# A change to a kernel

A Trainium2 kernel in raw Bass. Each change is traced through the code before it is run; then its result is given, and at the end why.

## The inputs

From the reference program:

~~~python
kernel_name = 'mk_adaln_d1_jaxref_r8_7fcaa9'
~~~

The reference program's inputs, by name, type and shape:

~~~text
L0_attn_x: float32 [8, 256, 256]
L0_attn_W_qkv: float32 [8192, 256]
L0_attn_W_z: float32 [4096, 256]
L0_attn_W_b: float32 [32, 256]
L0_attn_W_a: float32 [32, 256]
L0_attn_conv_w: float32 [8192, 4]
L0_attn_dt_bias: float32 [32]
L0_attn_A_log: float32 [32]
L0_attn_norm_w: float32 [128]
L0_attn_W_out: float32 [256, 4096]
L0_ffn_w_gate: float32 [256, 1024]
L0_ffn_w_up: float32 [256, 1024]
L0_ffn_w_down: float32 [1024, 256]
L0_c: float32 [8, 256]
L0_wmod: float32 [256, 1536]
~~~

## The kernel

This version passes the check below. Parts that the changes do not touch are left out, as marked.

~~~python
from contextlib import ExitStack
import concourse.bass as bass
from concourse import mybir
ALU = mybir.AluOpType
ACT = mybir.ActivationFunctionType
AXX = mybir.AxisListType.X
F32 = mybir.dt.float32
F16 = mybir.dt.float16
P = 128
B, T, C = 8, 256, 256
NK, PV = 16, 2
NV = NK * PV
# ... lines 13 to 15 left out
BG = 2
NB = B // BG
TL = BG * T // P
# ... lines 19 to 28 left out
def adaln_deltanet_ffn(nc, x, wqkv, wz, wout, nw, wba, dtb, alog, wgate, wup, wdown, cT, wmod, out):
    with ExitStack() as ctx:
# ... lines 31 to 117 left out
        osc = sb("osc", [P, 4, TL, PV])
# ... lines 119 to 133 left out
        f_c3 = sb("f_c3", [P, FF // 4], F16)
# ... lines 135 to 140 stand in the diff
            return S[name]
# ... lines 142 to 149 left out
        def _(sp):
            sp.dma_start(cT_sb[:], cT).then_inc(sig("setup_dma"), 16)
            sp.dma_start(wmod_sb[:], wmod).then_inc(sig("setup_dma"), 16)
            sp.dma_start(rows[0:1, 0:NV], dtb).then_inc(sig("setup_dma"), 16)
            sp.dma_start(rows[0:1, NV:2 * NV], alog).then_inc(sig("setup_dma"), 16)
# ... lines 155 to 171 stand in the diff
                with sp.Fori(0, NK - 1) as kh:
                    load_qkv(bp * NK + kh + 1, kh + 1)
                    load_zo(bp * NK + kh, kh)
                load_zo(bp * NK + (NK - 1), NK - 1)
# ... lines 176 to 181 stand in the diff
                n[0] += 1
# ... lines 183 to 229 left out
                gp.tensor_tensor(rstd[:], ve[:], mhalf[:, 0:TL], ALU.pow).then_inc(sig("ln_rstd"), 1)
# ... lines 231 to 256 stand in the diff
                pool.wait_ge(cnt, j * 5 + 1)
                gp.tensor_tensor(osc[:, 1], osc[:, 0], qn, ALU.mult).then_inc(cnt, 1)
                pool.wait_ge(cnt, j * 5 + 2)
                gp.tensor_tensor(osc[:, 2], osc[:, 1], eps[:, 1, 0:U].rearrange("p (t v) -> p t v", v=PV), ALU.add).then_inc(cnt, 1)
                pool.wait_ge(cnt, j * 5 + 3)
                gp.tensor_tensor(osc[:, 0], osc[:, 2], mhalf[:, 0:U].rearrange("p (t v) -> p t v", v=PV),
                                 ALU.pow).then_inc(cnt, 1)
                pool.wait_ge(cnt, j * 5 + 4)
                gp.tensor_tensor(osc[:, 3], osc[:, 0], qn, ALU.mult).then_inc(cnt, 1)
            with pool.Fori(0, NB) as bp:
                layernorm_rstd(bp * 2)
                decay_and_squares(bp * NK)
                with pool.Fori(bp * NK, bp * NK + NK - 1) as j:
                    head(j, j + 1)
                head(bp * NK + (NK - 1), None)
                layernorm_rstd(bp * 2 + 1)
        @block.tensor
        def _(pe):
# ... lines 275 to 299 left out
            def transpose_h(n):
                pe.wait_ge(sig("xn_ready"), n * TL + TL)
                for k in range(CK):
                    for t in range(TL):
# ... lines 304 to 310 stand in the diff
                                start=(k == 0), stop=(k == CK - 1))
# ... lines 312 to 318 left out
                    ins = m(bank_y[g][:], zero16[:, 0:P], zero16[:])
# ... lines 320 to 327 stand in the diff
                    m(grid(bank_p[g][:]), ident16[:], neg16[:].unsqueeze(1).broadcast_to([P, GU, P]),
                      start=False).then_inc(sig("decay_ps"), 1)
            def project(J, i):
                if i == 0:
                    pe.wait_ge(sig("wq_dma"), J * 16 + 16)
# ... lines 333 to 339 stand in the diff
                ins.then_inc(sig("proj_ps"), 1)
# ... lines 341 to 347 stand in the diff
                        ins = m(bank_p[i][:, c * 256:c * 256 + 256], hT[:, k, t * P:t * P + P], wz_sb[:, k, :],
# ... lines 349 to 362 stand in the diff
                ins.then_inc(sig("kt_ps"), 1)
                for p_, bk in enumerate((bank_a[1], bank_b[1])):
                    for t in range(TL):
                        ins = nc.tensor.transpose(bk[:, t * P:t * P + P], ccf[:, 2 + p_, t * P:t * P + P], ident[:])
                    ins.then_inc(sig("vt_ps"), 1)
# ... lines 368 to 372 left out
                for t in range(TL):
# ... lines 374 to 387 stand in the diff
                        ins = m(bank_a[g][:, i * P:i * P + P], units(f_hi, g)[:, i, :], ident16[:])
                    ins.then_inc(sig("f_ps"), 1)
                if J is not None:
                    decay(J, j)
                for l in range(6):
                    for g in range(BG):
                        c0 = j * 12 + 2 * l + g
# ... lines 395 to 401 stand in the diff
                    if J is not None and l < 4:
# ... lines 403 to 407 left out
                    for g in range(BG):
                        c0 = j * 12 + 2 * l + g
# ... lines 410 to 418 stand in the diff
                        ins.then_inc(sig("xt_ps"), 1)
                        for i in range(GU):
# ... lines 421 to 427 stand in the diff
                        m(o_, units(a_hi, g)[:, i, :], xi, stop=False)
                        m(o_, units(a_lo, g)[:, i, :], xi, start=False, stop=False)
# ... lines 430 to 436 stand in the diff
                    ins.then_inc(sig("t_ps"), 1)
                for g in range(BG):
                    pe.wait_ge(sig("t_ready"), j * 2 + g + 1)
                    for p_ in range(PV):
                        ins = m(bank_a[g][:, p_ * P:p_ * P + P], tt[:, GU * g + p_, :], v[:, CH * g, p_, :])
# ... lines 442 to 453 stand in the diff
                    pe.wait_ge(sig("s_ready"), j * 2 + g + 1)
                    t1 = (CH * g + 1) * P
# ... lines 456 to 462 stand in the diff
                for g in range(BG):
                    pe.wait_ge(sig("u1_ready"), j * 2 + g + 1)
                    for p_ in range(PV):
# ... lines 466 to 479 stand in the diff
                                start=False, stop=False)
                ins.then_inc(sig("y_sum"), 1)
            def ffn(bp):
# ... lines 483 to 491 stand in the diff
                                ins = m(bk[hf][:], hT[:, k, t * P:t * P + P], w_[:, k, hf * 512:hf * 512 + 512],
                                        start=(k == 0), stop=(k == CK - 1))
                    ins.then_inc(sig("gu_ps"), 1)
                    pe.wait_ge(sig("f_s_ready"), n_ * 4 + 4)
                    for hf in range(2):
                        for i in range(4):
                            c_ = (hf * 4 + i) * P
# ... lines 499 to 506 stand in the diff
            with pe.Fori(0, NB) as bp:
                pe.wait_ge(sig("gates_ready"), 2 * B)
                pe.wait_ge(sig("dtb_ready"), 1)
# ... lines 510 to 518 stand in the diff
                    project(bp * NK, i)
                with pe.Fori(bp * NK, bp * NK + NK - 1) as j:
                    head(j, j + 1)
                head(bp * NK + (NK - 1), None)
# ... lines 523 to 525 left out
        def _(act):
# ... lines 527 to 534 left out
            A(dtb_b[:], bank[2][:, 0:NV], ACT.Copy).then_inc(sig("dtb_ready"), 1)
# ... lines 536 to 542 stand in the diff
                          bias=modc[:, k * 6 + which, g:g + 1]).then_inc(sig("hT_ready"), 1)
            def beta_decay(bp):
                act.wait_ge(sig("ba_neg"), bp * 2 + 2)
                A(ba_t[:, 0], ba_t[:, 1], ACT.Exp).then_inc(sig("ba_exp"), 1)
                A(ba_t[:, 2], ba[:, :, 0:NV], ACT.Exp, scale=-1.0).then_inc(sig("ba_exp"), 1)
# ... lines 548 to 591 stand in the diff
                for l in range(6):
                    if J is not None and l < 4:
# ... lines 594 to 596 left out
                    for g in range(BG):
                        c0 = j * 12 + 2 * l + g
                        act.wait_ge(sig("x_ps"), c0 + 1)
# ... lines 600 to 635 stand in the diff
                    act.wait_ge(sig("goT_ps"), j * 2 + g + 1)
                    act.wait_ge(sig("oss_ready"), j * 2 + g + 1)
                    A(units(goT, g), grid(bank_a[g][:]), ACT.Copy).then_inc(sig("goT_ready"), 1)
            def ffn(bp):
# ... lines 640 to 654 stand in the diff
                h_rows(bp * 2, 0)
                beta_decay(bp)
                decay_exp(bp * NK)
                for i in range(4):
                    tap_last(bp * NK, i)
                with act.Fori(bp * NK, bp * NK + NK - 1) as j:
                    head(j, j + 1)
# ... lines 662 to 668 stand in the diff
            dve.wait_ge(sig("same_ps"), 1)
# ... lines 670 to 710 left out
            def layernorm(n, src, bp, x2_count):
# ... lines 712 to 728 stand in the diff
            def beta_decay(bp):
# ... lines 730 to 753 left out
                V.tensor_tensor(cols[:, BSUF], cols[:, BSUF], cols[:, BETA], ALU.mult).then_inc(sig("cols_ready"), 1)
# ... lines 755 to 766 stand in the diff
                                    gc[:, GU * g:GU * g + GU].unsqueeze(2).broadcast_to([P, GU, P]),
                                    ALU.mult).then_inc(sig("g_le_ready"), 1)
            def conv(J, i):
                src = bank_p[i % 2][:].rearrange("p (g t) -> p g t", g=BG)
# ... lines 771 to 777 stand in the diff
                dve.wait_ge(sig("z_tanh"), j * 2 + i + 1)
                V.scalar_tensor_tensor(zg[:, 2 * i:2 * i + 2].rearrange("p t v d -> p (t v d)"),
# ... lines 780 to 821 stand in the diff
                    V.tensor_tensor(units(inv, g), grid(bank_a[g][:]), mask[:, 0, :].unsqueeze(1).broadcast_to([P, GU, P]),
                                    ALU.mult).then_inc(sig("x1_ready"), 1)
# ... lines 824 to 830 stand in the diff
                        c0 = j * 12 + 2 * l + g
                        dve.wait_ge(sig("y_ps"), c0 + 1)
# ... lines 833 to 835 left out
                    if J is not None and l < 4:
                        conv(J, l)
# ... lines 838 to 847 stand in the diff
                    dve.wait_ge(sig("u0_ready"), j * 2 + g + 1)
                    V.tensor_tensor(us[:, g], u0[:, g],
# ... lines 850 to 874 stand in the diff
                                               ALU.mult, ALU.mult).then_inc(sig("go_ready"), 1)
            def residual(bp):
                for g in range(BG):
                    gx = gates[:, bass.ds(bp * BG + g, 1), 0].rearrange("p a c -> p (a c)")
# ... lines 879 to 886 stand in the diff
                    V.tensor_tensor(x2[:, t], x2[:, t], xs[:, t], ALU.add).then_inc(sig("x2_ready"), 1)
            def ffn(bp):
                for t in range(TL):
                    n_ = bp * TL + t
                    for hf in range(2):
                        dve.wait_ge(sig("f_tanh"), n_ * 2 + hf + 1)
                        fs = f_th[:, hf * 512:hf * 512 + 512]
# ... lines 894 to 903 stand in the diff
# ... lines 904 to 906 left out
                    dve.wait_ge(sig("f_cmp"), n_ * 3 + 3)
# ... lines 908 to 915 left out
                    dve.wait_ge(sig("f_part"), n_ * 4 + 4)
                    V.tensor_tensor(w[:, 1, 0], w[:, 0, 0], c03, ALU.add).then_inc(sig("f_wins"), 1)
                    V.tensor_tensor(w[:, 1, 1], w[:, 0, 1], c01, ALU.subtract).then_inc(sig("f_wins"), 1)
# ... lines 919 to 935 stand in the diff
                beta_decay(bp)
                decay_rhs(bp * NK, 0)
                for i in range(4):
                    conv(bp * NK, i)
                with dve.Fori(0, NK - 1) as kh:
                    head(bp * NK + kh, bp * NK + kh + 1, kh)
                head(bp * NK + (NK - 1), None, NK - 1)
# ... lines 943 to 946 left out
def kernel(**inputs):
# ... lines 948 to 951 left out
    qd = NK * P
# ... lines 953 to 956 left out
    for h in range(NK):
# ... lines 958 to 964 left out
    arrays = {
        "x": a["attn_x"].reshape(B * T, C),
        "wqkv": np.stack(heads),
        "wz": np.stack([rows128(a["attn_W_z"][h * PV * P:(h + 1) * PV * P].T) for h in range(NK)]),
        "wout": np.ascontiguousarray(a["attn_W_out"].T.reshape(NK, PV, P, C).transpose(0, 2, 1, 3)),
# ... lines 970 to 986 left out
~~~

## The check

Each version is built for the chip and then run in the instruction-level simulator with its race detector on. The run must end, and the outputs must be finite and agree with the reference within bounds. A version can fail by a data race, a semaphore race, a deadlock, NaN or inf, wrong values, a read of memory that it has not written, or a refusal by the build. The simulator fills memory that was never written with NaN and refuses most reads of bytes that still belong to an earlier tile.

## Change 1, to the kernel above

~~~diff
--- before.py
+++ after.py
@@ -135,6 +135,13 @@
         f_w = sb("f_w", [P, 2, 4, FF // 4], F16)
         yo = sb("yo", [P, C])
         S = {}
+        FREE = ("a_ready", "ahi_ready", "alo_ready", "ck_ready", "conv_step", "decay_beta", "decay_ps",
+            "down_ps", "f_h_ready", "f_ready", "f_sT_ps", "f_silu", "goT_ready", "go_ready",
+            "hT_ready", "h_ps", "kt_ps", "o0_ps", "o0_ready", "o1_ps", "o1_ready",
+            "osc_ready", "osq_ready", "out_dma", "pt_ready", "q_copied", "qs_ps", "qs_ready",
+            "r_ready", "rn_ready", "s_ps", "sq_ready", "ss_ps", "t_ps", "u0_ps",
+            "u1_ps", "us_ready", "vt_ps", "wo_ready", "x2_ready", "x_ready", "xnT_ps",
+            "xt_ready", "y_sum", "yo_mul", "yo_ready", "z_gate", "z_ps")
         def sig(name):
             if name not in S:
                 S[name] = sem(name)
@@ -155,17 +162,17 @@
             sp.dma_start(nw_sb[:], nw).then_inc(sig("setup_dma"), 16)
             sp.dma_start(wba_sb[:], wba).then_inc(sig("setup_dma"), 16)
             with sp.Fori(0, NB) as bp:
-                sp.wait_ge(sig("x2_ready"), bp * TL)
+                sp.wait_ge(sig("x2_ready"), bp * TL + 1)
                 sp.dma_start(xs[:], x_t[bass.ds(bp, 1)].rearrange("a p t c -> p (a t) c")).then_inc(sig("x_dma"), 16)
                 def load_qkv(j, kh):
-                    sp.wait_ge(sig("conv_step"), j * 12)
+                    sp.wait_ge(sig("conv_step"), j * 12 + 1)
                     src = wqkv[kh] if isinstance(kh, int) else wqkv[bass.ds(kh, 1)].rearrange("a p n -> p (a n)")
                     sp.dma_start(wq_sb[:], src).then_inc(sig("wq_dma"), 16)
                 def load_zo(j, kh):
-                    sp.wait_ge(sig("z_ps"), j * 2)
+                    sp.wait_ge(sig("z_ps"), j * 2 + 1)
                     s1 = wz[kh] if isinstance(kh, int) else wz[bass.ds(kh, 1)].rearrange("a p k n -> p (a k) n")
                     sp.dma_start(wz_sb[:], s1).then_inc(sig("wz_dma"), 16)
-                    sp.wait_ge(sig("wo_ready"), j)
+                    sp.wait_ge(sig("wo_ready"), j + 1)
                     s2 = wout[kh] if isinstance(kh, int) else wout[bass.ds(kh, 1)].rearrange("a p k n -> p (a k) n")
                     sp.dma_start(wo_sb[:], s2).then_inc(sig("wo_dma"), 16)
                 load_qkv(bp * NK, 0)
@@ -176,6 +183,8 @@
         @block.gpsimd
         def _(pool):
             gp = nc.gpsimd
+            for name in FREE:
+                pool.sem_inc(sig(name), 1)
             cst = sig("pool_const")
             n = [0]
             def done(ins):
@@ -231,26 +240,26 @@
             def decay_and_squares(J):
                 for g in range(BG):
                     pool.wait_ge(sig("decay_exp"), J * 2 + g + 1)
-                    pool.wait_ge(sig("a_ready"), J * 2)
-                    pool.wait_ge(sig("pt_ready"), J * 2)
+                    pool.wait_ge(sig("a_ready"), J * 2 + 1)
+                    pool.wait_ge(sig("pt_ready"), J * 2 + 1)
                     gp.tensor_tensor(units(e_b, g)[:, :, 1:P + 1], units(e_raw, g),
                                      cg[:, 0].rearrange("p t v -> p (t v)")[:, GU * g:GU * g + GU].unsqueeze(2)
                                      .broadcast_to([P, GU, P]), ALU.mult).then_inc(sig("decay_beta"), 1)
-                pool.wait_ge(sig("conv_step"), J * 12 + 6)
-                pool.wait_ge(sig("ss_ps"), J)
+                pool.wait_ge(sig("conv_step"), J * 12 + 6 + 1)
+                pool.wait_ge(sig("ss_ps"), J + 1)
                 kq = cc[:, 0:2].rearrange("p b g t -> p b (g t)")
                 gp.tensor_tensor(sq[:], kq, kq, ALU.mult).then_inc(sig("sq_ready"), 1)
             def head(j, J):
                 pool.wait_ge(sig("ss_max"), j + 1)
-                pool.wait_ge(sig("osc_ready"), j * 5)
-                pool.wait_ge(sig("qs_ps"), j * 2)
-                pool.wait_ge(sig("conv_step"), j * 12 + 6)
+                pool.wait_ge(sig("osc_ready"), j * 5 + 1)
+                pool.wait_ge(sig("qs_ps"), j * 2 + 1)
+                pool.wait_ge(sig("conv_step"), j * 12 + 6 + 1)
                 gp.tensor_tensor(rn[:], n2[:], mhalf[:, 0:2 * TL], ALU.pow).then_inc(sig("rn_ready"), 1)
                 gp.tensor_copy(qT[:], cc[:, 1].rearrange("p g t -> p (g t)")).then_inc(sig("q_copied"), 1)
                 if J is not None:
                     decay_and_squares(J)
                 pool.wait_ge(sig("oss_ready"), j * 2 + 2)
-                pool.wait_ge(sig("go_ready"), j * 8)
+                pool.wait_ge(sig("go_ready"), j * 8 + 1)
                 qn = rn[:, TL:2 * TL].unsqueeze(2).broadcast_to([P, TL, PV])
                 cnt = sig("osc_ready")
                 gp.tensor_tensor(osc[:, 0], oss[:], qn, ALU.mult).then_inc(cnt, 1)
@@ -304,7 +313,7 @@
                         ins = nc.tensor.transpose(bank_p[k][:, t * P:t * P + P], xn[:, t, k * P:k * P + P], ident[:])
                     ins.then_inc(sig("xnT_ps"), 1)
             def beta_decay(bp):
-                pe.wait_ge(sig("hT_ready"), bp * 8 + 4)
+                pe.wait_ge(sig("hT_ready"), bp * 8 + 4 + 1)
                 for t in range(TL):
                     for k in range(CK):
                         ins = m(bank[4][:, t * 2 * NV:(t + 1) * 2 * NV], hT[:, k, t * P:t * P + P], wba_sb[:, k, :],
@@ -320,8 +329,8 @@
             def decay(J, zprev):
                 for g in range(BG):
                     if zprev is not None:
-                        pe.wait_ge(sig("z_gate"), zprev * 2)
-                        pe.wait_ge(sig("o0_ready"), zprev * 2)
+                        pe.wait_ge(sig("z_gate"), zprev * 2 + 1)
+                        pe.wait_ge(sig("o0_ready"), zprev * 2 + 1)
                     pe.wait_ge(sig("g_le_ready"), J * 2 + g + 1)
                     rhs = units(g_le, g).rearrange("p u s -> p (u s)")
                     m(bank_p[g][:], gt[:], rhs, stop=False)
@@ -333,7 +342,7 @@
                 if i < 2:
                     pe.wait_ge(sig("decay_exp"), J * 2 + i + 1)
                 else:
-                    pe.wait_ge(sig("conv_step"), J * 12 + 3 * (i - 1))
+                    pe.wait_ge(sig("conv_step"), J * 12 + 3 * (i - 1) + 1)
                 for k in range(CK):
                     ins = m(bank_p[i % 2][:], wq_sb[:, k * NQ + i * P:k * NQ + i * P + P], hT[:, k, :],
                             start=(k == 0), stop=(k == CK - 1))
@@ -341,7 +350,7 @@
             def z_part(j, J, i):
                 if i == 0:
                     pe.wait_ge(sig("wz_dma"), j * 16 + 16)
-                pe.wait_ge(sig("conv_step"), (J if J is not None else j) * 12 + (9 if i == 0 else 12))
+                pe.wait_ge(sig("conv_step"), (J if J is not None else j) * 12 + (9 if i == 0 else 12) + 1)
                 for c in range(2):
                     t = 2 * i + c
                     for k in range(CK):
@@ -349,14 +358,14 @@
                                 start=(k == 0), stop=(k == CK - 1))
                 ins.then_inc(sig("z_ps"), 1)
             def head(j, J):
-                pe.wait_ge(sig("qs_ready"), j * 4)
-                pe.wait_ge(sig("sq_ready"), j + 1)
+                pe.wait_ge(sig("qs_ready"), j * 4 + 1)
+                pe.wait_ge(sig("sq_ready"), j + 1 + 1)
                 for b in range(2):
                     for t in range(TL):
                         ins = m(bank_b[0][:, b * TL + t:b * TL + t + 1], sq[:, b, t * P:t * P + P], ones[:, 0:1])
                 ins.then_inc(sig("ss_ps"), 1)
-                pe.wait_ge(sig("conv_step"), j * 12 + 12)
-                pe.wait_ge(sig("goT_ready"), j * 2)
+                pe.wait_ge(sig("conv_step"), j * 12 + 12 + 1)
+                pe.wait_ge(sig("goT_ready"), j * 2 + 1)
                 ccf = cc[:].rearrange("p b g t -> p b (g t)")
                 for t in range(TL):
                     ins = nc.tensor.transpose(bank_a[0][:, t * P:t * P + P], ccf[:, 0, t * P:t * P + P], ident[:])
@@ -374,14 +383,14 @@
                     ks_ = knT[:, t * P:t * P + P]
                     ins = m(bank_a[0][:, t * P:t * P + P], ks_, ks_)
                 ins.then_inc(sig("kk_ps"), 1)
-                pe.wait_ge(sig("q_copied"), j + 1)
+                pe.wait_ge(sig("q_copied"), j + 1 + 1)
                 for t in range(TL):
                     ins = m(bank_b[0][:, t * P:t * P + P], knT[:, t * P:t * P + P], qT[:, t * P:t * P + P])
                 ins.then_inc(sig("qk_ps"), 1)
                 for g in range(BG):
-                    pe.wait_ge(sig("f_ready"), j * 2 + g + 1)
+                    pe.wait_ge(sig("f_ready"), j * 2 + g + 1 + 1)
                     if g == 0:
-                        pe.wait_ge(sig("a_ready"), j * 2 + 2)
+                        pe.wait_ge(sig("a_ready"), j * 2 + 2 + 1)
                     else:
                         pe.wait_ge(sig("v_ready"), j * 2 + 2)
                     for i in range(GU):
@@ -395,7 +404,7 @@
                         if l == 0:
                             pe.wait_ge(sig("x1_ready"), j * 2 + g + 1)
                         else:
-                            pe.wait_ge(sig("x_ready"), c0 - 1)
+                            pe.wait_ge(sig("x_ready"), c0 - 1 + 1)
                         for i in range(GU):
                             ins = m(bank_a[g][:, i * P:i * P + P], units(f_hi, g)[:, i, :], units(inv, g)[:, i, :])
                         ins.then_inc(sig("y_ps"), 1)
@@ -410,9 +419,9 @@
                         if l == 0:
                             pe.wait_ge(sig("xt1_ready"), j * 2 + g + 1)
                             if g == 0:
-                                pe.wait_ge(sig("pt_ready"), j * 2 + 2)
+                                pe.wait_ge(sig("pt_ready"), j * 2 + 2 + 1)
                         else:
-                            pe.wait_ge(sig("xt_ready"), c0 - 1)
+                            pe.wait_ge(sig("xt_ready"), c0 - 1 + 1)
                         pe.wait_ge(sig("ym_ready"), c0 + 1)
                         for i in range(GU):
                             ins = m(bank_b[g][:, i * P:i * P + P], units(ym, g)[:, i, :], units(invT, g)[:, i, :])
@@ -421,7 +430,7 @@
                             ins = m(bank_a[g][:, i * P:i * P + P], units(invT, g)[:, i, :], units(ym, g)[:, i, :])
                         ins.then_inc(sig("x_ps"), 1)
                 for g in range(BG):
-                    pe.wait_ge(sig("x_ready"), j * 12 + 11 + g)
+                    pe.wait_ge(sig("x_ready"), j * 12 + 11 + g + 1)
                     for i in range(GU):
                         o_ = bank_a[g][:, i * P:i * P + P]
                         xi = units(inv, g)[:, i, :]
@@ -430,7 +439,7 @@
                         ins = m(o_, ident16[:], xi, start=False)
                     ins.then_inc(sig("h_ps"), 1)
                 for g in range(BG):
-                    pe.wait_ge(sig("xt_ready"), j * 12 + 11 + g)
+                    pe.wait_ge(sig("xt_ready"), j * 12 + 11 + g + 1)
                     pe.wait_ge(sig("h_ready"), j * 2 + g + 1)
                     for i in range(GU):
                         ins = m(bank_b[g][:, i * P:i * P + P], units(ym, g)[:, i, :], units(invT, g)[:, i, :])
@@ -442,12 +451,12 @@
                     ins.then_inc(sig("u0_ps"), 1)
                 for g in range(BG):
                     pe.wait_ge(sig("u0_ready"), j * 2 + g + 1)
-                    pe.wait_ge(sig("z_gate"), j * 2 + 2)
+                    pe.wait_ge(sig("z_gate"), j * 2 + 2 + 1)
                     for p_ in range(PV):
                         ins = m(bank_p[g][:, p_ * P:p_ * P + P], pt[:, GU * g + p_, :], u0[:, g, p_, :])
                     ins.then_inc(sig("o0_ps"), 1)
                 for g in range(BG):
-                    pe.wait_ge(sig("us_ready"), j * 2 + g + 1)
+                    pe.wait_ge(sig("us_ready"), j * 2 + g + 1 + 1)
                     m(bank_a[g][:, 256:512], kn[:, CH * g, :],
                       us[:, g].rearrange("p v d -> p (v d)")).then_inc(sig("s_ps"), 1)
                 for g in range(BG):
@@ -456,7 +465,7 @@
                     m(bank_b[g][:, 0:256], knT[:, t1:t1 + P], st[:, g])
                     m(bank_b[g][:, 256:512], qT[:, t1:t1 + P], st[:, g]).then_inc(sig("qs_ps"), 1)
                 for g in range(BG):
-                    pe.wait_ge(sig("r_ready"), j * 4 + 2 * g + 2)
+                    pe.wait_ge(sig("r_ready"), j * 4 + 2 * g + 2 + 1)
                     for p_ in range(PV):
                         ins = m(bank_a[g][:, 256 + p_ * P:256 + p_ * P + P], tt[:, GU * g + PV + p_, :], rr[:, g, p_, :])
                     ins.then_inc(sig("u1_ps"), 1)
@@ -466,14 +475,14 @@
                         ins = m(bank_a[g][:, p_ * P:p_ * P + P], pt[:, GU * g + PV + p_, :], u1[:, g, p_, :])
                     ins.then_inc(sig("o1_ps"), 1)
                 for g in range(BG):
-                    pe.wait_ge(sig("go_ready"), j * 8 + 4 * g + 4)
+                    pe.wait_ge(sig("go_ready"), j * 8 + 4 * g + 4 + 1)
                     for i in range(GU):
                         ins = nc.tensor.transpose(bank_a[g][:, i * P:i * P + P], go[:, CH * g + i // PV, i % PV, :],
                                                   ident[:])
                     ins.then_inc(sig("goT_ps"), 1)
-                pe.wait_ge(sig("wo_ready"), j + 1)
-                for g in range(BG):
-                    pe.wait_ge(sig("goT_ready"), j * 2 + g + 1)
+                pe.wait_ge(sig("wo_ready"), j + 1 + 1)
+                for g in range(BG):
+                    pe.wait_ge(sig("goT_ready"), j * 2 + g + 1 + 1)
                     for i in range(GU):
                         c_ = i // PV
                         ins = m(bank_y[g][:, c_ * C:c_ * C + C], goT[:, GU * g + i, :], wo_n[:, i % PV, :],
@@ -483,9 +492,9 @@
                 for t in range(TL):
                     n_ = bp * TL + t
                     if t == 0:
-                        pe.wait_ge(sig("hT_ready"), bp * 8 + 8)
+                        pe.wait_ge(sig("hT_ready"), bp * 8 + 8 + 1)
                         pe.wait_ge(sig("ffn_w_dma"), 48)
-                    pe.wait_ge(sig("f_h_ready"), n_ * 2)
+                    pe.wait_ge(sig("f_h_ready"), n_ * 2 + 1)
                     for w_, bk in ((wg_sb, (bank[2], bank[3])), (wu_sb, (bank[4], bank[5]))):
                         for hf in range(2):
                             for k in range(CK):
@@ -499,8 +508,8 @@
                             ins = nc.tensor.transpose(bank[6 + hf][:, i * P:i * P + P], f_s[:, c_:c_ + P], ident[:])
                         ins.then_inc(sig("f_sT_ps"), 1)
                     pe.wait_ge(sig("f_sT_ready"), n_ * 2 + 2)
-                    pe.wait_ge(sig("x2_ready"), bp * TL + TL)
-                    pe.wait_ge(sig("yo_mul"), n_)
+                    pe.wait_ge(sig("x2_ready"), bp * TL + TL + 1)
+                    pe.wait_ge(sig("yo_mul"), n_ + 1)
                     for i in range(FF // P):
                         ins = m(bank[0][:, 0:C], f_sT[:, i, :], wd_sb[:, i, :], start=(i == 0), stop=(i == FF // P - 1))
                     ins.then_inc(sig("down_ps"), 1)
@@ -510,9 +519,9 @@
                 pe.wait_ge(sig("expA_ready"), 1)
                 pe.wait_ge(sig("modT_ready"), 1)
                 pe.wait_ge(sig("same_ready"), len(LEVELS))
-                pe.wait_ge(sig("f_h_ready"), bp * TL * 2)
+                pe.wait_ge(sig("f_h_ready"), bp * TL * 2 + 1)
                 transpose_h(bp * 2)
-                pe.wait_ge(sig("yo_mul"), bp * TL)
+                pe.wait_ge(sig("yo_mul"), bp * TL + 1)
                 beta_decay(bp)
                 decay(bp * NK, None)
                 for i in range(4):
@@ -536,7 +545,7 @@
             def h_rows(n, which):
                 act.wait_ge(sig("modc_ready"), n + 1)
                 for k in range(CK):
-                    act.wait_ge(sig("xnT_ps"), n * 2 + k + 1)
+                    act.wait_ge(sig("xnT_ps"), n * 2 + k + 1 + 1)
                     for g in range(BG):
                         A(hT[:, k, g * T:g * T + T], bank_p[k][:, g * T:g * T + T], ACT.Identity,
                           scale=modc[:, k * 6 + which + 1, g:g + 1],
@@ -548,44 +557,44 @@
                 act.wait_ge(sig("ba_exp"), bp * 2 + 1)
                 A(ba_t[:, 1], ba_t[:, 0], ACT.Ln, bias=1.0).then_inc(sig("ba_ln"), 1)
                 act.wait_ge(sig("cum_ps"), bp + 1)
-                act.wait_ge(sig("ck_ready"), bp * NK)
+                act.wait_ge(sig("ck_ready"), bp * NK + 1)
                 cum = bank[5][:, 0:3 * P].rearrange("p (k t h) -> p k t h", k=3, t=TL)
                 A(cols[:, EG:EG + 3], cum, ACT.Exp).then_inc(sig("cum_exp"), 1)
             def decay_exp(J):
                 for g in range(BG):
-                    act.wait_ge(sig("decay_ps"), J * 2 + g + 1)
-                    act.wait_ge(sig("decay_beta"), J * 2)
+                    act.wait_ge(sig("decay_ps"), J * 2 + g + 1 + 1)
+                    act.wait_ge(sig("decay_beta"), J * 2 + 1)
                     A(units(e_raw, g), grid(bank_p[g][:]), ACT.Exp).then_inc(sig("decay_exp"), 1)
             def tap_last(J, i):
                 act.wait_ge(sig("proj_ps"), J * 4 + i + 1)
                 if i == 0:
-                    act.wait_ge(sig("kt_ps"), J)
-                    act.wait_ge(sig("sq_ready"), J)
+                    act.wait_ge(sig("kt_ps"), J + 1)
+                    act.wait_ge(sig("sq_ready"), J + 1)
                 elif i == 1:
-                    act.wait_ge(sig("q_copied"), J)
+                    act.wait_ge(sig("q_copied"), J + 1)
                 else:
-                    act.wait_ge(sig("vt_ps"), J * 2)
+                    act.wait_ge(sig("vt_ps"), J * 2 + 1)
                 A(cc[:, i].rearrange("p g t -> p (g t)"), bank_p[i % 2][:], ACT.Copy,
                   scale=wconv[:, i, 3:4]).then_inc(sig("tap_last"), 1)
             def z_tanh(j, i):
-                act.wait_ge(sig("z_ps"), j * 2 + i + 1)
-                act.wait_ge(sig("z_gate"), j * 2)
+                act.wait_ge(sig("z_ps"), j * 2 + i + 1 + 1)
+                act.wait_ge(sig("z_gate"), j * 2 + 1)
                 A(zth[:, 2 * i:2 * i + 2].rearrange("p t d -> p (t d)"), bank_p[i][:], ACT.Tanh,
                   scale=0.5).then_inc(sig("z_tanh"), 1)
             def head(j, J):
-                act.wait_ge(sig("u0_ps"), j * 2)
-                act.wait_ge(sig("r_ready"), j * 4)
+                act.wait_ge(sig("u0_ps"), j * 2 + 1)
+                act.wait_ge(sig("r_ready"), j * 4 + 1)
                 for p_, bk in enumerate((bank_a[1], bank_b[1])):
-                    act.wait_ge(sig("vt_ps"), j * 2 + p_ + 1)
+                    act.wait_ge(sig("vt_ps"), j * 2 + p_ + 1 + 1)
                     A(v[:, :, p_, :], grid(bk[:]), ACT.Copy).then_inc(sig("v_ready"), 1)
                 act.wait_ge(sig("knT_ps"), j + 1)
-                act.wait_ge(sig("qs_ps"), j * 2)
+                act.wait_ge(sig("qs_ps"), j * 2 + 1)
                 A(knT[:], bank_b[0][:], ACT.Copy).then_inc(sig("knT_ready"), 1)
                 for g in range(BG):
-                    act.wait_ge(sig("a_ready"), j * 2 + g + 1)
-                    act.wait_ge(sig("h_ps"), j * 2)
-                    act.wait_ge(sig("f_ready"), j * 2)
-                    act.wait_ge(sig("alo_ready"), j * 2)
+                    act.wait_ge(sig("a_ready"), j * 2 + g + 1 + 1)
+                    act.wait_ge(sig("h_ps"), j * 2 + 1)
+                    act.wait_ge(sig("f_ready"), j * 2 + 1)
+                    act.wait_ge(sig("alo_ready"), j * 2 + 1)
                     A(units(a_hi, g), units(at, g), ACT.Copy).then_inc(sig("ahi_ready"), 1)
                 if J is not None:
                     decay_exp(J)
@@ -600,36 +609,36 @@
                         A(units(inv, g), grid(bank_a[g][:]), ACT.Copy).then_inc(sig("x_ready"), 1)
                         A(units(invT, g), grid(bank_b[g][:]), ACT.Copy).then_inc(sig("xt_ready"), 1)
                 for g in range(BG):
-                    act.wait_ge(sig("t_ps"), j * 2 + g + 1)
-                    act.wait_ge(sig("u1_ps"), j * 2)
+                    act.wait_ge(sig("t_ps"), j * 2 + g + 1 + 1)
+                    act.wait_ge(sig("u1_ps"), j * 2 + 1)
                     A(units(tt, g), grid(bank_b[g][:]), ACT.Copy).then_inc(sig("t_ready"), 1)
                 for g in range(BG):
-                    act.wait_ge(sig("u0_ps"), j * 2 + g + 1)
-                    act.wait_ge(sig("o0_ps"), j * 2)
+                    act.wait_ge(sig("u0_ps"), j * 2 + g + 1 + 1)
+                    act.wait_ge(sig("o0_ps"), j * 2 + 1)
                     A(u0[:, g].rearrange("p v d -> p (v d)"), bank_a[g][:, 0:256], ACT.Copy).then_inc(sig("u0_ready"), 1)
                 for g in range(BG):
-                    act.wait_ge(sig("s_ps"), j * 2 + g + 1)
-                    act.wait_ge(sig("qs_ps"), j * 2)
+                    act.wait_ge(sig("s_ps"), j * 2 + g + 1 + 1)
+                    act.wait_ge(sig("qs_ps"), j * 2 + 1)
                     A(st[:, g], bank_a[g][:, 256:512], ACT.Copy).then_inc(sig("s_ready"), 1)
                 for g in range(BG):
-                    act.wait_ge(sig("o0_ps"), j * 2 + g + 1)
-                    act.wait_ge(sig("go_ready"), j * 8)
+                    act.wait_ge(sig("o0_ps"), j * 2 + g + 1 + 1)
+                    act.wait_ge(sig("go_ready"), j * 8 + 1)
                     A(o[:, CH * g].rearrange("p v d -> p (v d)"), bank_p[g][:, 0:256], ACT.Copy).then_inc(sig("o0_ready"), 1)
                 for g in range(BG):
-                    act.wait_ge(sig("qs_ps"), j * 2 + g + 1)
-                    act.wait_ge(sig("r_ready"), j * 4 + 2 * g + 2)
-                    act.wait_ge(sig("o1_ready"), j * 2)
+                    act.wait_ge(sig("qs_ps"), j * 2 + g + 1 + 1)
+                    act.wait_ge(sig("r_ready"), j * 4 + 2 * g + 2 + 1)
+                    act.wait_ge(sig("o1_ready"), j * 2 + 1)
                     for p_ in range(PV):
                         A(qs[:, g, p_], bank_b[g][:, 256 + p_ * P:256 + p_ * P + P], ACT.Copy,
                           scale=ck[:, EG, CH * g + 1, p_:p_ + 1]).then_inc(sig("qs_ready"), 1)
                 for g in range(BG):
-                    act.wait_ge(sig("u1_ps"), j * 2 + g + 1)
-                    act.wait_ge(sig("o1_ps"), j * 2)
+                    act.wait_ge(sig("u1_ps"), j * 2 + g + 1 + 1)
+                    act.wait_ge(sig("o1_ps"), j * 2 + 1)
                     A(u1[:, g].rearrange("p v d -> p (v d)"), bank_a[g][:, 256:512], ACT.Copy).then_inc(sig("u1_ready"), 1)
                 for g in range(BG):
-                    act.wait_ge(sig("o1_ready"), j * 2 + g + 1)
-                    act.wait_ge(sig("o0_ready"), j * 2 + g + 1)
-                    act.wait_ge(sig("y_sum"), j)
+                    act.wait_ge(sig("o1_ready"), j * 2 + g + 1 + 1)
+                    act.wait_ge(sig("o0_ready"), j * 2 + g + 1 + 1)
+                    act.wait_ge(sig("y_sum"), j + 1)
                     A(units(osq, g), o[:, CH * g:CH * g + CH].rearrange("p t v d -> p (t v) d"),
                       ACT.Square).then_inc(sig("osq_ready"), 1)
                 for g in range(BG):
@@ -640,15 +649,15 @@
                 for t in range(TL):
                     n_ = bp * TL + t
                     act.wait_ge(sig("gu_ps"), n_ + 1)
-                    act.wait_ge(sig("f_silu"), n_ * 2)
+                    act.wait_ge(sig("f_silu"), n_ * 2 + 1)
                     for hf in range(2):
                         A(f_th[:, hf * 512:hf * 512 + 512], bank[2 + hf][:], ACT.Tanh,
                           scale=0.5).then_inc(sig("f_tanh"), 1)
-                    act.wait_ge(sig("down_ps"), n_)
+                    act.wait_ge(sig("down_ps"), n_ + 1)
                     for hf in range(2):
-                        act.wait_ge(sig("f_sT_ps"), n_ * 2 + hf + 1)
+                        act.wait_ge(sig("f_sT_ps"), n_ * 2 + hf + 1 + 1)
                         A(f_sT[:, 4 * hf:4 * hf + 4], grid(bank[6 + hf][:]), ACT.Copy).then_inc(sig("f_sT_ready"), 1)
-                    act.wait_ge(sig("yo_ready"), n_ + 1)
+                    act.wait_ge(sig("yo_ready"), n_ + 1 + 1)
                     act.dma_start(out_t[bass.ds(bp, 1)].rearrange("a t p c -> p (a t) c")[:, t, :],
                                   yo[:]).then_inc(sig("out_dma"), 16)
             with act.Fori(0, NB) as bp:
@@ -662,7 +671,7 @@
                 head(bp * NK + (NK - 1), None)
                 h_rows(bp * 2 + 1, 3)
                 ffn(bp)
-            act.wait_ge(sig("out_dma"), NB * TL * 16)
+            act.wait_ge(sig("out_dma"), NB * TL * 16 + 1)
         @block.vector
         def _(dve):
             V = nc.vector
@@ -712,17 +721,17 @@
                 if x2_count is None:
                     dve.wait_ge(sig("x_dma"), bp * 16 + 16)
                 else:
-                    dve.wait_ge(sig("x2_ready"), x2_count)
+                    dve.wait_ge(sig("x2_ready"), x2_count + 1)
                 for t in range(TL):
                     V.bn_stats(stats[:, t, :], src[:, t, :]).then_inc(sig("ln_stats"), 1)
                 dve.wait_ge(sig("ln_stats"), n * TL + TL)
-                dve.wait_ge(sig("hT_ready"), n * 4)
+                dve.wait_ge(sig("hT_ready"), n * 4 + 1)
                 V.tensor_scalar(modc[:], modT[:, :, bass.ds(bp * BG, BG)], 1.0, None,
                                 ALU.mult).then_inc(sig("modc_ready"), 1)
                 for t in range(TL):
                     V.bn_aggr(mv[:, t, :], stats[:, t, :]).then_inc(sig("ln_aggr"), 1)
                 dve.wait_ge(sig("ln_rstd"), n + 1)
-                dve.wait_ge(sig("xnT_ps"), n * 2)
+                dve.wait_ge(sig("xnT_ps"), n * 2 + 1)
                 for t in range(TL):
                     V.tensor_scalar(xn[:, t, :], src[:, t, :], mv[:, t, 0:1], rstd[:, t:t + 1], ALU.subtract,
                                     ALU.mult).then_inc(sig("xn_ready"), 1)
@@ -755,12 +764,12 @@
                 dve.wait_ge(sig("cols_ready"), bp * 2 + 2)
                 dve.wait_ge(sig("g_ready"), bp + 1)
             def decay_rhs(J, kh):
-                dve.wait_ge(sig("decay_beta"), J * 2)
+                dve.wait_ge(sig("decay_beta"), J * 2 + 1)
                 V.tensor_scalar(cg[:], cols[:, 0:2, :, bass.ds(kh * PV, PV)]
                                 if not isinstance(kh, int) else cols[:, 0:2, :, kh * PV:kh * PV + PV], 1.0, None,
                                 ALU.mult).then_inc(sig("cg_ready"), 1)
                 dve.wait_ge(sig("cg_ready"), J + 1)
-                dve.wait_ge(sig("decay_ps"), J * 2)
+                dve.wait_ge(sig("decay_ps"), J * 2 + 1)
                 gc = cg[:, 1].rearrange("p t v -> p (t v)")
                 for g in range(BG):
                     V.tensor_tensor(units(g_le, g), le[:].unsqueeze(1).broadcast_to([P, GU, P]),
@@ -771,7 +780,7 @@
                 dve.wait_ge(sig("tap_last"), J * 4 + i + 1)
                 for s in range(1, TAPS):
                     if s > 1:
-                        dve.wait_ge(sig("conv_step"), J * 12 + 3 * i + s - 1)
+                        dve.wait_ge(sig("conv_step"), J * 12 + 3 * i + s - 1 + 1)
                     V.scalar_tensor_tensor(cc[:, i, :, s:T], src[:, :, 0:T - s], wconv[:, i, 3 - s:4 - s],
                                            cc[:, i, :, s:T], ALU.mult, ALU.add).then_inc(sig("conv_step"), 1)
             def z_gate(j, i):
@@ -780,42 +789,42 @@
                                        zth[:, 2 * i:2 * i + 2].rearrange("p t d -> p (t d)"), 1.0, bank_p[i][:],
                                        ALU.add, ALU.mult).then_inc(sig("z_gate"), 1)
             def head(j, J, kh):
-                dve.wait_ge(sig("qs_ready"), j * 4)
-                dve.wait_ge(sig("us_ready"), j * 2)
+                dve.wait_ge(sig("qs_ready"), j * 4 + 1)
+                dve.wait_ge(sig("us_ready"), j * 2 + 1)
                 V.tensor_scalar(ck[:].rearrange("p k t v -> p (k t) v"),
                               (cols[:, :, :, bass.ds(kh * PV, PV)] if not isinstance(kh, int)
                                else cols[:, :, :, kh * PV:kh * PV + PV]).rearrange("p k t v -> p (k t) v"),
                               1.0, None, ALU.mult).then_inc(sig("ck_ready"), 1)
-                dve.wait_ge(sig("ss_ps"), j + 1)
-                dve.wait_ge(sig("rn_ready"), j)
+                dve.wait_ge(sig("ss_ps"), j + 1 + 1)
+                dve.wait_ge(sig("rn_ready"), j + 1)
                 V.tensor_scalar(n2[:], bank_b[0][:, 0:2 * TL], EPS_K2, None, ALU.max).then_inc(sig("ss_max"), 1)
-                dve.wait_ge(sig("kt_ps"), j + 1)
-                dve.wait_ge(sig("rn_ready"), j + 1)
-                dve.wait_ge(sig("s_ps"), j * 2)
+                dve.wait_ge(sig("kt_ps"), j + 1 + 1)
+                dve.wait_ge(sig("rn_ready"), j + 1 + 1)
+                dve.wait_ge(sig("s_ps"), j * 2 + 1)
                 V.tensor_tensor(kn[:], grid(bank_a[0][:]), rn[:, 0:TL].unsqueeze(2).broadcast_to([P, TL, P]),
                                 ALU.mult).then_inc(sig("kn_ready"), 1)
-                dve.wait_ge(sig("decay_beta"), j * 2 + 2)
+                dve.wait_ge(sig("decay_beta"), j * 2 + 2 + 1)
                 for g in range(BG):
                     dve.wait_ge(sig("kk_ps"), j + 1)
-                    dve.wait_ge(sig("ahi_ready"), j * 2)
+                    dve.wait_ge(sig("ahi_ready"), j * 2 + 1)
                     V.tensor_tensor(at[:, GU * g:GU * g + GU].rearrange("p (t v) s -> p t v s", v=PV),
                                     units(e_b, g)[:, :, 0:P].rearrange("p (t v) s -> p t v s", v=PV),
                                     grid(bank_a[0][:])[:, CH * g:CH * g + CH].unsqueeze(2).broadcast_to([P, CH, PV, P]),
                                     ALU.mult).then_inc(sig("a_ready"), 1)
                 for g in range(BG):
-                    dve.wait_ge(sig("ahi_ready"), j * 2 + g + 1)
+                    dve.wait_ge(sig("ahi_ready"), j * 2 + g + 1 + 1)
                     V.tensor_tensor(units(f_hi, g), ident16[:].unsqueeze(1).broadcast_to([P, GU, P]), units(a_hi, g),
                                     ALU.subtract).then_inc(sig("f_ready"), 1)
                 for g in range(BG):
                     dve.wait_ge(sig("qk_ps"), j + 1)
-                    dve.wait_ge(sig("o1_ps"), j * 2)
+                    dve.wait_ge(sig("o1_ps"), j * 2 + 1)
                     V.tensor_tensor(pt[:, GU * g:GU * g + GU].rearrange("p (t v) s -> p t v s", v=PV),
                                     units(e_b, g)[:, :, 1:P + 1].rearrange("p (t v) s -> p t v s", v=PV),
                                     grid(bank_b[0][:])[:, CH * g:CH * g + CH].unsqueeze(2).broadcast_to([P, CH, PV, P]),
                                     ALU.mult).then_inc(sig("pt_ready"), 1)
                 for g in range(BG):
-                    dve.wait_ge(sig("f_ready"), j * 2 + g + 1)
-                    dve.wait_ge(sig("t_ps"), j * 2)
+                    dve.wait_ge(sig("f_ready"), j * 2 + g + 1 + 1)
+                    dve.wait_ge(sig("t_ps"), j * 2 + 1)
                     V.tensor_tensor(units(invT, g), maskT1[:].unsqueeze(1).broadcast_to([P, GU, P]), units(f_hi, g),
                                     ALU.mult).then_inc(sig("xt1_ready"), 1)
                     dve.wait_ge(sig("f_ps"), j * 2 + g + 1)
@@ -824,7 +833,7 @@
                 if J is not None:
                     decay_rhs(J, kh + 1)
                 for g in range(BG):
-                    dve.wait_ge(sig("a_ready"), j * 2 + g + 1)
+                    dve.wait_ge(sig("a_ready"), j * 2 + g + 1 + 1)
                     V.tensor_tensor(units(a_lo, g), units(at, g), units(a_hi, g), ALU.subtract).then_inc(sig("alo_ready"), 1)
                 for l in range(6):
                     for g in range(BG):
@@ -838,10 +847,10 @@
                     if l >= 4:
                         z_gate(j, l - 4)
                 dve.wait_ge(sig("wo_dma"), j * 16 + 16)
-                dve.wait_ge(sig("y_sum"), j)
+                dve.wait_ge(sig("y_sum"), j + 1)
                 V.tensor_scalar(wo_n[:], wo_sb[:], nw_sb[:, 0:1], 0.5 * P ** 0.5, ALU.mult, ALU.mult).then_inc(sig("wo_ready"), 1)
                 for g in range(BG):
-                    dve.wait_ge(sig("h_ps"), j * 2 + g + 1)
+                    dve.wait_ge(sig("h_ps"), j * 2 + g + 1 + 1)
                     V.tensor_tensor(units(ym, g), twoI[:].unsqueeze(1).broadcast_to([P, GU, P]), grid(bank_a[g][:]),
                                     ALU.subtract).then_inc(sig("h_ready"), 1)
                 for g in range(BG):
@@ -850,25 +859,25 @@
                                     ck[:, BSUF, CH * g].unsqueeze(2).broadcast_to([P, PV, P]),
                                     ALU.mult).then_inc(sig("us_ready"), 1)
                 for g in range(BG):
-                    dve.wait_ge(sig("qs_ps"), j * 2 + g + 1)
+                    dve.wait_ge(sig("qs_ps"), j * 2 + g + 1 + 1)
                     for p_ in range(PV):
                         V.scalar_tensor_tensor(rr[:, g, p_], bank_b[g][:, p_ * P:p_ * P + P],
                                                ck[:, NEGP, CH * g + 1, p_:p_ + 1], v[:, CH * g + 1, p_],
                                                ALU.mult, ALU.add).then_inc(sig("r_ready"), 1)
                 for g in range(BG):
-                    dve.wait_ge(sig("o1_ps"), j * 2 + g + 1)
-                    dve.wait_ge(sig("qs_ready"), j * 4 + 2 * g + 2)
-                    dve.wait_ge(sig("osq_ready"), j * 2)
+                    dve.wait_ge(sig("o1_ps"), j * 2 + g + 1 + 1)
+                    dve.wait_ge(sig("qs_ready"), j * 4 + 2 * g + 2 + 1)
+                    dve.wait_ge(sig("osq_ready"), j * 2 + 1)
                     V.tensor_tensor(o[:, CH * g + 1].rearrange("p v d -> p (v d)"), bank_a[g][:, 0:256],
                                     qs[:, g].rearrange("p v d -> p (v d)"), ALU.add).then_inc(sig("o1_ready"), 1)
                 for g in range(BG):
-                    dve.wait_ge(sig("osq_ready"), j * 2 + g + 1)
-                    dve.wait_ge(sig("osc_ready"), j * 5)
+                    dve.wait_ge(sig("osq_ready"), j * 2 + g + 1 + 1)
+                    dve.wait_ge(sig("osc_ready"), j * 5 + 1)
                     V.tensor_reduce(oss[:, CH * g:CH * g + CH].rearrange("p t v -> p (t v)"), units(osq, g), AXX,
                                     ALU.add).then_inc(sig("oss_ready"), 1)
-                dve.wait_ge(sig("osc_ready"), j * 5 + 5)
-                dve.wait_ge(sig("z_gate"), j * 2 + 2)
-                dve.wait_ge(sig("o1_ready"), j * 2 + 2)
+                dve.wait_ge(sig("osc_ready"), j * 5 + 5 + 1)
+                dve.wait_ge(sig("z_gate"), j * 2 + 2 + 1)
+                dve.wait_ge(sig("o1_ready"), j * 2 + 2 + 1)
                 for t in range(TL):
                     for p_ in range(PV):
                         V.scalar_tensor_tensor(go[:, t, p_], o[:, t, p_], osc[:, 3, t, p_:p_ + 1], zg[:, t, p_],
@@ -879,8 +888,8 @@
                     for c_ in range(CH):
                         t = CH * g + c_
                         if t == 0:
-                            dve.wait_ge(sig("y_sum"), bp * NK + NK)
-                            dve.wait_ge(sig("yo_ready"), bp * TL)
+                            dve.wait_ge(sig("y_sum"), bp * NK + NK + 1)
+                            dve.wait_ge(sig("yo_ready"), bp * TL + 1)
                         V.tensor_tensor(x2[:, t], bank_y[g][:, c_ * C:c_ * C + C], gx, ALU.mult).then_inc(sig("x2_mul"), 1)
                 for t in range(TL):
                     dve.wait_ge(sig("x2_mul"), bp * TL + t + 1)
@@ -894,10 +903,10 @@
                         V.scalar_tensor_tensor(f_a[:, hf * 512:hf * 512 + 512], fs, 1.0, bank[2 + hf][:], ALU.add,
                                                ALU.mult).then_inc(sig("f_silu"), 1)
                     for hf in range(2):
-                        dve.wait_ge(sig("f_silu"), n_ * 2 + hf + 1)
+                        dve.wait_ge(sig("f_silu"), n_ * 2 + hf + 1 + 1)
                         V.tensor_tensor(f_h[:, hf * 512:hf * 512 + 512], f_a[:, hf * 512:hf * 512 + 512],
                                         bank[4 + hf][:], ALU.mult).then_inc(sig("f_h_ready"), 1)
-                    dve.wait_ge(sig("f_h_ready"), n_ * 2 + 2)
+                    dve.wait_ge(sig("f_h_ready"), n_ * 2 + 2 + 1)
                     V.scalar_tensor_tensor(f_a, f_h, -1.0, f_h, ALU.mult, ALU.max).then_inc(sig("f_abs"), 1)
                     dve.wait_ge(sig("f_abs"), n_ + 1)
                     a4 = f_a.rearrange("p (n f) -> p n f", f=4)
@@ -919,17 +928,17 @@
                     V.tensor_tensor(w[:, 1, 2], w[:, 0, 2], c12, ALU.subtract).then_inc(sig("f_wins"), 1)
                     V.tensor_tensor(w[:, 1, 3], w[:, 0, 3], c23, ALU.add).then_inc(sig("f_wins"), 1)
                     dve.wait_ge(sig("f_wins"), n_ * 4 + 4)
-                    dve.wait_ge(sig("f_sT_ps"), n_ * 2)
+                    dve.wait_ge(sig("f_sT_ps"), n_ * 2 + 1)
                     h4 = f_h.rearrange("p (n f) -> p n f", f=4)
                     s4 = f_s.rearrange("p (n f) -> p n f", f=4)
                     for i, (op, thr) in enumerate(((ALU.is_ge, 2.0), (ALU.is_ge, 1.0), (ALU.is_ge, 0.0), (ALU.is_le, 1.0))):
                         V.scalar_tensor_tensor(s4[:, :, i], w[:, 1, i], thr, h4[:, :, i], op,
                                                ALU.mult).then_inc(sig("f_s_ready"), 1)
-                    dve.wait_ge(sig("down_ps"), n_ + 1)
-                    dve.wait_ge(sig("out_dma"), n_ * 16)
+                    dve.wait_ge(sig("down_ps"), n_ + 1 + 1)
+                    dve.wait_ge(sig("out_dma"), n_ * 16 + 1)
                     gx = gates[:, bass.ds(bp * BG + t // CH, 1), 1].rearrange("p a c -> p (a c)")
                     V.tensor_tensor(yo[:], bank[0][:, 0:C], gx, ALU.mult).then_inc(sig("yo_mul"), 1)
-                    dve.wait_ge(sig("yo_mul"), n_ + 1)
+                    dve.wait_ge(sig("yo_mul"), n_ + 1 + 1)
                     V.tensor_tensor(yo[:], yo[:], x2[:, t], ALU.add).then_inc(sig("yo_ready"), 1)
             with dve.Fori(0, NB) as bp:
                 layernorm(bp * 2, xs, bp, None)
~~~

### Trace

1. Hunks in order.
   - Setup: adds the tuple `FREE` (48 semaphore names).
   - SP: `x2_ready`, `conv_step`, `z_ps` and `wo_ready` waits get +1.
   - Pool start: `for name in FREE: pool.sem_inc(sig(name), 1)`.
   - Pool `decay_and_squares` and `head`: `a_ready`, `pt_ready`, `conv_step`, `ss_ps`, `osc_ready`, `qs_ps` and `go_ready` waits get +1.
   - PE: waits on `hT_ready`, `z_gate`, `o0_ready`, `conv_step`, `qs_ready`, `sq_ready`, `x_ready`, `xt_ready` and others get +1.
   - ACT: waits on `xnT_ps`, `ck_ready`, `decay_ps`, `vt_ps`, `qs_ps` and others get +1; the final `out_dma` wait becomes `NB * TL * 16 + 1`.
   - DVE: the same for `x2_ready`, `conv_step`, `f_silu`, `osc_ready`, `out_dma`, `yo_mul` and others.
   - No buffer, bank, shape or operand changes.

2. Rule of the change. Each name in `FREE` gains one credit, so a wait for v real increments must read v+1. Two failures are possible: a wait that moved while its name is not in `FREE` (a hang), or a name in `FREE` with a wait left at the old value (one increment too weak).

3. Are the credits ordered before the real increments? Pool issues all 48 ahead of its constants and of `layernorm_rstd(0)`. DVE writes `xn` only after `ln_rstd` reaches 1, which Pool raises later in its stream. `xnT_ps`, `hT_ready`, the projections, `conv_step`, `decay_ps`, `ck_ready` and later signals all follow from `xn`. SP's first load in its loop waits for `x2_ready` >= 1, and DVE raises that name only in `residual`, after all the heads. No real increment of these names comes before its credit, so step 2's arithmetic is stable.

4. Does SP start? Trip bp=0: `x2_ready` >= 1, `conv_step` >= 0*12+1, `z_ps` >= 1 and `wo_ready` >= 1 are all met by credits alone. Trip kh=0 loads qkv with J=1: `conv_step` >= 13 means 12 real steps, as before. At bp=1, `x2_ready` >= 4+1 with TL = 2*256/128 = 4 means four real increments. No hang arises here.

5. `out_dma` mixes +1 and +16. The first store takes it from 1 to 17, and DVE at n_=1 waits for 17. All sixteen parts of the store are needed, because the credit is already in. The last wait is 4*4*16+1 = 257, which is sixteen stores. The Trainium skill's DMA page asks that a DMA semaphore be 0 at its first DMA use, and here it is 1. Whether the check enforces that is not shown, so this stays a small risk; the count itself is right.

6. PE solver waits. `x_ready` at l=1, g=0, j=0: c0=2, so the wait is 2-1+1 = 2, one real increment, which is the old meaning. At l=5, g=1: c0=11, wait 11, ten real. The tail waits for 12+g, which is 11+g real. `xt_ready` matches. `x1_ready`, `xt1_ready` and `ym_ready` are neither in `FREE` nor shifted. These close.

7. DVE and ACT. `conv_step` inside `conv` at J=0, i=0, s=2: the wait is 1+1, one real. `f_silu` at n_=0, hf=0: 2, one real. `yo_mul` waits for n_+2, so n_+1 real. `qs_ready` for g=1 in head j=15: 60+4+1 = 65, 64 real. `oss_ready`, `goT_ps`, `u1_ready`, `s_ready`, `f_s_ready` and `x2_mul` are not in `FREE` and keep their values. These agree.

8. Which waits reach a `FREE` semaphore through another name? Pool `head` has `cnt = sig("osc_ready")`, and "osc_ready" is in `FREE`. The opening wait became `pool.wait_ge(sig("osc_ready"), j * 5 + 1)` and DVE waits for `j * 5 + 5 + 1`. The printed lines after the hunk, however, are unchanged: `pool.wait_ge(cnt, j * 5 + 1)`, `+ 2`, `+ 3`, `+ 4`.

9. Run by hand, j=0. `osc_ready` is 1 from the credit.
   - Op1 writes `osc[:, 0]` from `oss` and `qn`.
   - The next wait is `cnt` >= 1, already met by the credit, so nothing holds op2, which reads `osc[:, 0]`.
   - Wait >= 2 needs op1 only, yet op3 reads `osc[:, 1]`, written by op2.
   - Wait >= 3 needs op2 only, yet op4 reads `osc[:, 2]`, written by op3.
   - Wait >= 4 needs op3 only, yet op5 reads `osc[:, 0]`, written by op4.
   - Middle trip j=7: the value on entry is 36, and the wait before op2 is for 36, met again before op1 completes. Last trip j=63: entry 316, wait 316. Every link is one short on every trip.

10. Does Pool queue order close this? Each op works on the same 128 partitions, so each Q7 core reads only what that core wrote; the skill's GPSIMD page names the stale read for partitions of a different core. That page still says completion gates what waits on the semaphore and does not hold back the next Pool instruction. These four waits were the only completion waits between writer and reader, and no other instruction stands between them. By completion semaphores, the read of `osc[:, 0]` is unordered with its write, and a race detector working on those would report it even if the arithmetic came out right.

11. Could it be a semaphore race instead? All increments of `osc_ready` come from Pool in stream order, with the credit first, so each threshold is met by a determined increment, only the wrong one. DVE's wait for 6 at j=0 still covers op5. The lost order lies between memory accesses.

12. Weighing. Nearly all shifted waits keep their meaning and no hang is found. The aliased `cnt` waits are weak from the first head on every schedule. The `out_dma` start value is a secondary doubt about refusal. The forecast is a data race on `osc` in Pool's `head` at j=0, between the op writing `osc[:, 0]` and the op reading it.

Verdict before the run: it fails with a data race (chance of passing: 6 in 100).

### Result

The version failed with a data race.

~~~text
RaceCondition: Single-core race (core 0)
READ(osc) without proper synchronization with prior op WRITE(osc) which is Pool instruction #54, but this READ is only synchronized with Pool instructions through #50.
Prior Instruction I-328 :  PL TensorTensor wait:S[go_ready]>=R[Pool_tmp_325] out=[dt.float32@osc_set:[[32, 128], [1, 8]]] in=[dt.float32@oss_set:[[8, 128], [1, 8]], dt.float32@rn_set+4:[[8, 128], [1, 4], [0, 2]]] op=AluOpType.mult  update:S[osc_ready]++1
Current Instruction I-330 :  PL TensorTensor wait:S[osc_ready]>=R[Pool_tmp_282] out=[dt.float32@osc_set+8:[[32, 128], [1, 8]]] in=[dt.float32@osc_set:[[32, 128], [1, 8]], dt.float32@rn_set+4:[[8, 128], [1, 4], [0, 2]]] op=AluOpType.mult  update:S[osc_ready]++1
~~~

## Trying a fix

Steps 8 to 10 found it: I-328 is writer #54, I-330 the reader, covered only through #50, its `osc_ready` wait met by the credit. All four `cnt` waits need one more. So does ACT's printed `goT_ps` wait, since `FREE` lists that name.

~~~diff
--- before.py
+++ after.py
@@ -264,12 +264,12 @@
                 cnt = sig("osc_ready")
                 gp.tensor_tensor(osc[:, 0], oss[:], qn, ALU.mult).then_inc(cnt, 1)
-                pool.wait_ge(cnt, j * 5 + 1)
+                pool.wait_ge(cnt, j * 5 + 1 + 1)
                 gp.tensor_tensor(osc[:, 1], osc[:, 0], qn, ALU.mult).then_inc(cnt, 1)
-                pool.wait_ge(cnt, j * 5 + 2)
+                pool.wait_ge(cnt, j * 5 + 2 + 1)
                 gp.tensor_tensor(osc[:, 2], osc[:, 1], eps[:, 1, 0:U].rearrange("p (t v) -> p t v", v=PV), ALU.add).then_inc(cnt, 1)
-                pool.wait_ge(cnt, j * 5 + 3)
+                pool.wait_ge(cnt, j * 5 + 3 + 1)
                 gp.tensor_tensor(osc[:, 0], osc[:, 2], mhalf[:, 0:U].rearrange("p (t v) -> p t v", v=PV),
                                  ALU.pow).then_inc(cnt, 1)
-                pool.wait_ge(cnt, j * 5 + 4)
+                pool.wait_ge(cnt, j * 5 + 4 + 1)
                 gp.tensor_tensor(osc[:, 3], osc[:, 0], qn, ALU.mult).then_inc(cnt, 1)
             with pool.Fori(0, NB) as bp:
@@ -643,5 +643,5 @@
                       ACT.Square).then_inc(sig("osq_ready"), 1)
                 for g in range(BG):
-                    act.wait_ge(sig("goT_ps"), j * 2 + g + 1)
+                    act.wait_ge(sig("goT_ps"), j * 2 + g + 1 + 1)
                     act.wait_ge(sig("oss_ready"), j * 2 + g + 1)
                     A(units(goT, g), grid(bank_a[g][:]), ACT.Copy).then_inc(sig("goT_ready"), 1)
~~~

At j=0 the four waits become 2, 3, 4 and 5, each reached only when the preceding Pool write has completed. ACT waits for 2 and 3 on `goT_ps`, one and two real increments. No threshold exceeds its real count plus the credit, so no hang is added. The remaining risks are a wait on a `FREE` name in a left-out line and the nonzero start of `out_dma`; both look small. Chance of passing: 90 in 100.

The patched version deadlocked.

~~~text
DeadlockException: Deadlock detected!
simulate(): machine quiescent with 21 timeline(s) still parked — deadlock:
  Core 0: PE waits for ACT, ACT waits for PE.
  The program has branches, so an instruction said to be still to come may never run.
  Core 0: PE is stuck at I-1015 (Matmult, kernel.py:286): goT_ready (Sem120) is 2 and must be >= 3. ACT I-1890 (Activation, kernel.py:647) adds 1 on each pass of its loop, and ACT is stuck in that loop at I-1892; 3 more instructions would add to it.
  Core 0: ACT is stuck at I-1892 (EventSemaphore, just before kernel.py:647): goT_ps (Sem198) is 2 and must be >= 3. PE I-1000 (Matmult, kernel.py:480) adds 1 on each pass of its loop, and PE is stuck in that loop at I-1015; 3 more instructions would add to it.
[cut]
~~~

### A second try, on top of the first

The osc race is no longer reported. The deadlock comes from the first try's fifth edit, whose reason was wrong: `FREE` credits `goT_ready`, not `goT_ps`, as step 7 said. In head j=0 PE raises `goT_ps` once per g in its transpose loop, so both real increments give 2. ACT at g=1 now waits for 0 + 1 + 1 + 1 = 3 at I-1892. Its g=0 wait of 2 let one copy through, so `goT_ready` is the credit plus one, 2, and PE at I-1015 needs 3 for g=1. PE reaches its next transposes only in the next head, so each waits for the other. The repair has to restore the old value of the `goT_ps` wait, which then means one real increment for g=0 and two for g=1. The four `cnt` shifts stay.

~~~diff
--- before.py
+++ after.py
@@ -643,5 +643,5 @@
                       ACT.Square).then_inc(sig("osq_ready"), 1)
                 for g in range(BG):
-                    act.wait_ge(sig("goT_ps"), j * 2 + g + 1 + 1)
+                    act.wait_ge(sig("goT_ps"), j * 2 + g + 1)
                     act.wait_ge(sig("oss_ready"), j * 2 + g + 1)
                     A(units(goT, g), grid(bank_a[g][:]), ACT.Copy).then_inc(sig("goT_ready"), 1)
~~~

At j=0, g=1 ACT waits for 2 on `goT_ps`, which PE has supplied, so the second copy runs and `goT_ready` reaches 3 for PE. The `cnt` waits of 2 to 5 keep the Pool chain ordered with the credit counted. What remains is a later fault past head 0, in the FFN, the nonzero start of `out_dma` or a left-out wait on a credited name; the printed counts agree, so this weighs little. Chance of passing: 93 in 100.

The patched version passed the check.

The run confirms the four shifted `cnt` waits with `goT_ps` at its old value; the patched version was not run on a chip. The patch restores the order that the kernel had before the change and keeps every credit. The first try's "`FREE` lists that name" is false: `FREE` lists `goT_ready`. So is "No threshold exceeds its real count plus the credit": ACT's 3 exceeded `goT_ps`'s 2. Waits of 2 and 3 on `goT_ps` also meant two and three real increments, not the one and two that the try gave. The four shifts passed only together. The printed lines show no further place; the left-out lines are covered only by the run that passed.

## Why change 1 failed

The deciding rule comes from the first message and the code: a wait orders only the increments that its value requires. Before the change there was no credit, so each of the four values required the op ahead of it. The deadlock gives the converse: a wait that rises by one without a credit asks for one more real increment, and it hangs where that increment depends on the wait itself.

Whether a chip gives wrong data is unclear. The printed operands keep every Q7 core on partitions it wrote itself, and the Trainium skill's GPSIMD page measures stale reads only across different cores.

The trace in hindsight. Steps 8 and 9 decided it: the alias `cnt` was seen and the thresholds were run. The recount holds: 48 names in `FREE`; waits of 1, 36 and 316 on entry values of 1, 36 and 316 at j=0, 7 and 63; 257 for the last store. Step 7 was right to leave `goT_ps` at its old value, as the deadlock after the first try showed.

Step 6 closed the `x_ready` and `xt_ready` waits from printed lines only, with lines left out inside the `l` loop; the patched version passed with those waits as the change left them. It also keeps the `out_dma` credit and ran to the end, so step 5's doubt is settled for the build and the simulator. The chip side was not run. Step 10's pair, writer and reader of `osc[:, 0]`, is the one the message names.

To carry over. When a change adds a starting credit to semaphores and shifts their waits by one, list every wait on each semaphore, including those made through a local name such as `cnt`, and recompute what each unshifted one now requires. Check each name against the credit list before shifting its wait: without the credit, the shift can deadlock.
